# A change to a kernel

A Trainium2 kernel in raw Bass. Each change is traced through the code before it is run; then its result is given, and at the end why.

## The inputs

From the reference program:

~~~python
kernel_name = 'mk_seq_postln_d2_jaxref_r8_b3aab1'
~~~

The reference program's inputs, by name, type and shape:

~~~text
L0_attn_x: float32 [16, 256, 128]
L0_attn_W_state: float32 [128, 128]
L0_attn_b_state: float32 [128]
L0_attn_W_gate: float32 [128, 128]
L0_attn_b_gate: float32 [128]
L0_ffn_gate_w: float32 [8, 128]
L0_ffn_shared_gate: float32 [256, 128]
L0_ffn_shared_up: float32 [256, 128]
L0_ffn_shared_down: float32 [128, 256]
L0_ffn_r_gate: float32 [8, 256, 128]
L0_ffn_r_up: float32 [8, 256, 128]
L0_ffn_r_down: float32 [8, 128, 256]
L1_attn_Wq_w: float32 [128, 128]
L1_attn_Wq_b: float32 [128]
L1_attn_Wk_w: float32 [128, 128]
L1_attn_Wk_b: float32 [128]
L1_attn_Wv_w: float32 [128, 128]
L1_attn_Wv_b: float32 [128]
L1_attn_Wo_w: float32 [128, 128]
L1_attn_Wo_b: float32 [128]
L1_attn_Ww_w: float32 [16, 128]
L1_attn_Ww_b: float32 [16]
L1_attn_Wr_w: float32 [16, 128]
L1_attn_Wr_b: float32 [16]
L1_ffn_Wqkv: float32 [6, 128, 3072]
L1_ffn_q_scale: float32 [6, 64]
L1_ffn_k_scale: float32 [6, 64]
L1_ffn_Wo: float32 [6, 1024, 128]
L1_ffn_ln_g: float32 [6, 128]
L1_ffn_ln_b: float32 [6, 128]
L1_ffn_W1: float32 [6, 128, 682]
L1_ffn_b1: float32 [6, 682]
L1_ffn_W2: float32 [6, 341, 128]
L1_ffn_b2: float32 [6, 128]
~~~

## The kernel

This version passes the check below. Parts that the changes do not touch are left out, as marked.

~~~python
from contextlib import ExitStack
import numpy as np
# ... lines 3 to 8 stand in the diff
X_AX = mybir.AxisListType.X
P = 128
NB, NT, C = 16, 256, 128
NC, W = 8, 32
N = NB * W
DEPTH, HEADS, DH = 6, 16, 64
INNER = HEADS * DH
DI = 341
# ... lines 17 to 22 stand in the diff
        self.q, self.at, self.t = q, at, t
class Queue:
# ... lines 25 to 31 stand in the diff
        return tok
class Dmas:
    def __init__(self, sem):
        self.sem, self.n = sem, 0
def flat(after):
    for t in after:
        if isinstance(t, (list, tuple)):
            yield from flat(t)
        elif t is not None:
            yield t
# ... lines 42 to 44 left out
        for _, after in q.ops:
# ... lines 46 to 50 left out
        for n, at in enumerate(sorted(named[q])):
            value[(q, at)] = n + 1
    return value
def play(q, eng, value):
    seen = {}
    for i, (fn, after) in enumerate(q.ops):
# ... lines 57 to 60 left out
        for src, v in need.items():
            if seen.get(src, 0) < v:
                eng.wait_ge(src.sem, v)
                seen[src] = v
        ins = fn(eng)
        if (q, i) in value:
            ins.then_inc(q.sem, 1)
def take_turns(lanes, known):
# ... lines 69 to 72 left out
    while True:
        best = None
        for g in lanes:
# ... lines 76 to 79 left out
            for n in needs:
                if isinstance(n, Ring):
                    n = n.soonest()
                elif isinstance(n, tuple):
                    n = known.get(n, False)
                if n is False:
# ... lines 86 to 98 stand in the diff
            rank, q, needs = ahead[g]
            if rank >= best[1]:
                continue
            t = q.clock
            for n in needs:
# ... lines 104 to 106 left out
                    n = known.get(n, False)
                if n is False:
# ... lines 109 to 115 stand in the diff
class Ring:
    def __init__(self, bank, banks):
        self.bank, self.free_now, self.readers = bank, list(banks), {b: [] for b in banks}
    def when(self, b):
        return max([t.t for t in flat(self.readers[b])], default=0.0)
# ... lines 121 to 132 left out
    at, out = 0, {}
# ... lines 134 to 137 left out
KC, KC_N = columns([("ident", 128), ("center", 128), ("heads", 16), ("mean", 1), ("rank", 8), ("mask", 3 * 64)])
WA, WA_N = columns([("ws", 128), ("wg", 128), ("router", 8), ("sg", 256), ("su", 256), ("sd", 256),
                    ("eg", E * 256), ("eu", E * 256), ("ed", E * 256)])
WB, WB_N = columns([("wq", 128), ("wk", 128), ("ww", 128), ("wr", 128), ("wv", 8 * 128), ("wo", 128), ("perm", 8 * 128)])
BA, BA_N = columns([("bs", 1), ("bg", 1), ("bq", 1), ("bk", 1), ("bw", 1), ("br", 1), ("bv", 8), ("bo", 1)])
def program(nc, x_d, kc_d, wa_d, wb_d, ba_d, tab_d, qs_d, wqkv_d, wo_d, w1_d, w2_d, vec_d, out_d, keep_d):
    with ExitStack() as ctx:
        def sb(name, shape, dt=F32):
            return ctx.enter_context(nc.sbuf_tensor(name, shape, dt))
        def sem(name):
            return ctx.enter_context(nc.semaphore(name))
        bank = [ctx.enter_context(nc.psum_tensor(f"bank{i}", [P, 512], F32)) for i in range(8)]
        pe, dv, ac, po = (Queue(sem(n)) for n in ("s_pe", "s_dv", "s_ac", "s_po"))
        sp = Queue(sem("s_sp"))
        def size(ap):
            n = 1
            for d in ap.shape[1:]:
                n *= d
            return n
        def dma(group, out, in_, *after):
            group.n += 16
            k = sp(lambda e: e.dma_start(out, in_).then_inc(group.sem, 16) and None, 0.65, *after)
            return Tok(group, group.n, k.t + 2.0)
        def mm(out, l, r, *after, st=True, sp_=True):
# ... lines 162 to 167 stand in the diff
            return ac(lambda e: e.activation(out, in_, f, scale=scale, bias=bias), 0.06 + size(out) / 1200, *after)
        def tt(q, out, a, b, op, *after):
            n = size(out)
            return q(lambda e: e.tensor_tensor(out, a, b, op), 0.066 + n / 960 if q is dv else 0.1 + 0.00175 * n if n > 512 else 0.1 + 0.0021 * n, *after)
        def stt(out, a, s, b, op0, op1, *after):
            return dv(lambda e: e.scalar_tensor_tensor(out, a, s, b, op0, op1), 0.1 + size(out) / 960, *after)
        def ts(out, a, s1, s2, op0, op1, *after):
# ... lines 175 to 177 left out
            return dv(lambda e: e.tensor_scalar(out, a, s1, s2, op0, op1), cost, *after)
        def red(out, in_, op, *after):
            return dv(lambda e: e.tensor_reduce(out, in_, axis=X_AX, op=op), 0.066 + size(in_) / 960, *after)
        kc = sb("kc", [P, KC_N])
        ba = sb("ba", [P, BA_N])
        hb = sb("hb", [P, 3])
# ... lines 184 to 199 stand in the diff
        ss = sb("ss", [P, 2, 32])
        nw = sb("nw", [P, 2, 3, 32])
        qT = sb("qT", [P, 2, 8, P])
        S = sb("S", [P, 2, 1024])
# ... lines 204 to 207 left out
        mx = sb("mx", [P, 2, 2, 16])
        rs = sb("rs", [P, 2, 2, 16])
# ... lines 210 to 216 stand in the diff
        gg = sb("gg", [P, 3, N])
        hh = sb("hh", [P, 3, N])
        ident = kc[:, KC["ident"]]
        g_kc, g_wa, g_vec, g_keep, g_out = (Dmas(sem(n)) for n in ("d_kc", "d_wa", "d_vec", "d_keep", "d_out"))
        g_x = [Dmas(sem(f"d_x{i}")) for i in range(2)]
# ... lines 222 to 236 stand in the diff
            yield rank, dv, [k]
            k = dv(lambda e: e.tensor_scalar(y.bitcast(I32), t.bitcast(I32), -1.0, MAGIC, ALU.mult, ALU.add), n, k)
            for _ in range(3):
                yield rank, dv, [k]
                k = tt(dv, t, y, y, ALU.mult, k)
# ... lines 242 to 247 left out
        def layernorm(rank, ring, b, src, src_ready, last, busy):
            bc, bs = LN[b]
            yield rank, pe, [ring, src_ready]
            i, pb, free = ring.take()
            k = mm(pb[:, :], kc[:, KC["center"]], src, free, src_ready, t_kc)
            yield rank, ac, [k, busy]
            a1 = act(bc, pb[:, :], ACT.Copy, k, busy)
            a2 = act(bs, pb[:, :], ACT.Square, k, busy)
            ring.free(i, a1, a2)
            yield rank, pe, [ring, a2]
            i, pb, free = ring.take()
            for j in range(4):
                k = mm(pb[:, j:j + 1], bs[:, 128 * j:128 * j + 128], kc[:, KC["mean"]], a2, free)
            yield rank, dv, [k]
            k = ts(lv[:, b, :], pb[:, 0:4], 1e-5, None, ALU.add, None, k)
            ring.free(i, k)
            yield rank, dv, [k]
            k = yield from rsqrt(rank, lv[:, b, :], lr[:, b, 0, :], lr[:, b, 1, :], k)
            yield rank, pe, [ring, k]
            i, pb, free = ring.take()
            for j in range(4):
                k2 = mm(pb[:, 128 * j:128 * j + 128], lr[:, b, 0, j:j + 1].to_broadcast([P, P]), ident, k, free)
            yield rank, dv, [k2, a1]
            k = last(bc, pb[:, :], [k2, a1])
            ring.free(i, k)
            return k
        ringA = Ring(bank, range(8))
        V = lambda i: big0[:, 1024 + 512 * i:1536 + 512 * i]
        pP, tg, hist = V(0), V(1), [V(2), V(3)]
# ... lines 277 to 283 stand in the diff
        step_in = sb("step_in", [P, 2, NB])
        lg = sb("lg", [P, 4, 8])
# ... lines 286 to 288 left out
        Ar = sb("Ar", [P, 2, W])
# ... lines 290 to 292 left out
        t_zero = dv(lambda e: e.memset(zero[:, :], 0.0), 0.1)
        st = {}
        def K(when, *key):
            return key if when else None
        def recurrence():
            state = None
            for c in range(NC):
# ... lines 300 to 312 left out
                kg = act(tg, pb[:, :], ACT.Tanh, k, half, st.get(("u0", c - 1)), scale=0.5, bias=hb[:, 0:1])
# ... lines 314 to 329 left out
        def first_norm():
            for c in range(NC):
                yield c, dv, [("hist", c)]
                k1 = stt(rA, tg, 1.0, hist[c % 2], ALU.add, ALU.mult, st["hist", c], st["kg", c], st.get(("x1", c - 1)))
                st["u0", c] = k1
                yield c, dv, [k1]
                k2 = stt(rA, rA, 0.5, xin[c % 2], ALU.mult, ALU.add, k1)
                st["u1", c] = k2
                yield c, dv, [K(c >= 2, "x1_read", c - 2)]
                last = lambda xc, rstd, w: tt(dv, x1[c % 2], xc, rstd, ALU.mult, w, st.get(("x1_read", c - 2)))
# ... lines 340 to 346 stand in the diff
            for c in range(NC):
                x = x1[c % 2]
                yield c, pe, [("x1", c), ringA]
                ready = st["x1", c]
# ... lines 351 to 354 left out
                raw = pb[:, 0:32].rearrange("p (j e) -> p j e", e=8)
# ... lines 356 to 411 left out
        def experts():
            n_hm = 0
            for c in range(NC):
                x, ready = x1[c % 2], st.get(("x1", c))
                got = []
                for e in range(E):
# ... lines 418 to 422 left out
                    for n in range(4):
# ... lines 424 to 429 left out
                        got[n][2] = mm(got[n][1][:, :], wa[:, w0:w0 + 128], src, got[n][2] if e == 0 else None, k, st=(e == 0),
                                       sp_=(e == E - 1))
                    st["xe", e % 2] = got[3][2]
                kh = []
# ... lines 434 to 436 left out
                ia, acc, free = ringA.take()
# ... lines 438 to 441 left out
                for e in range(E):
                    for f in range(2):
# ... lines 444 to 447 left out
                        if f == 0:
                            k0 = k
# ... lines 450 to 463 left out
        def fast_weights():
            for c in range(NC):
                x = x2[c % 2]
                yield c, pe, [("x2", c)]
                ready = st["x2", c]
                done = st.get("fw_done")
# ... lines 470 to 485 stand in the diff
                    for j in range(4):
                        a = 16 * (4 * n + j)
                        k = mm(pb[:, a:a + 16], s[:, 128 * j:128 * j + 128], kc[:, KC["heads"]], w, free)
                nm, y, t = (sq[:, 0, 128 * n:128 * n + 128] for n in range(3))
# ... lines 490 to 494 left out
                wide = m2[:, :, :].rearrange("p a b -> p (a b)")
# ... lines 496 to 499 left out
                for n, (s, w, d) in enumerate(((q_s, kq, qn), (k_s, kk, kw))):
                    yield c, pe, [ringA, k]
                    i, pb, free = ringA.take()
                    for j in range(4):
                        a = 128 * (4 * n + j)
                        k2 = mm(pb[:, 128 * j:128 * j + 128], wide[:, a:a + 128], ident, k, free)
# ... lines 506 to 510 left out
                kn = stt(kw, tw, 1.0, kw, ALU.add, ALU.mult, kw_, out[1])
                yield c, pe, [ringA]
                ia, acc, acc_free = ringA.take()
                ahead = None
                for r in range(9):
                    nxt = None
# ... lines 517 to 524 stand in the diff
                        k = stt(pr, pb[:, :], ba[:, b1:b1 + 1], kw, ALU.add, ALU.mult, k, kn)
                        ringA.free(i, k)
                        yield c, dv, [k]
                        k = red(Ar[:, r % 2, :], pr.rearrange("p (s t) -> p t s", s=NB), ALU.add, k, st.get(("Ar", r % 2)))
                        z = zr[r % 2]
                        yield c, po, [k]
                        k = tt(po, bt(z), bt(qn), Ar[:, r % 2, :].unsqueeze(1).to_broadcast([P, NB, W]), ALU.mult, k, out[0],
                               st.get(("zr", r % 2)))
                        st["Ar", r % 2] = k
                        nxt = (r, z, k)
# ... lines 535 to 542 stand in the diff
                k = stt(tq, tq, 1.0, acc[:, :], ALU.add, ALU.mult, ka, kr_)
# ... lines 544 to 550 stand in the diff
                ringA.free(i, k)
                st["x2_read", c] = k
                last = lambda xc, rstd, w: tt(dv, Xr[:, c, :], xc, rstd, ALU.mult, w)
                k = st["x", c] = yield from layernorm(c, ringA, 2, rC, k, last, st.get(("x", c - 1)))
                dma(g_keep, keep_d[:, c, :], Xr[:, c, :], k)
        take_turns([recurrence(), first_norm(), router(), shared(), experts(), fast_weights()], st)
        print("ESTA", [round(q.clock) for q in (pe, dv, ac, po, sp)])
        phase = [Tok(q, len(q.ops) - 1, q.clock) for q in (pe, dv, ac, po)]
        t_keep = Tok(g_keep, g_keep.n, sp.clock + 2.0)
# ... lines 560 to 563 left out
        rg = Ring(bank, [0, 1, 2, 3])
        for b in rg.readers:
            rg.readers[b] = phase
        L = {}
        units = [(l, c) for l in range(DEPTH) for c in range(NC)]
        tiles = [(u, i) for u in range(len(units)) for i in range(4)]
        NG, NU = len(tiles), len(units)
# ... lines 571 to 591 stand in the diff
            edge = zero if c == 0 else halo[:, kind, :]
            yield rank, ac, list(flat(after))
            a = [act(dst[0:64, :], Xr[0:64, c, :], ACT.Copy, *after)]
            yield rank, ac, []
            a.append(act(d[64:128, :, 1:W], v[64:128, :, 0:W - 1], ACT.Copy, *after))
            yield rank, ac, []
            a.append(act(d[64:128, :, 0], edge[64:128, :], ACT.Copy, *after, L.get(("halo", kind)), t_zero))
            yield rank, ac, [a[-1]]
            L["halo", kind] = act(halo[64:128, kind, :], v[64:128, :, W - 1], ACT.Copy, *after, a[-1])
# ... lines 601 to 646 stand in the diff
                    L["sq", 4 * g + part] = kr
                    yield rank, po, [k2]
                    ka = tt(po, m1[:, part, :], m1[:, part, :], m2[:, s3, :], ALU.add, k1, k2)
# ... lines 650 to 660 stand in the diff
                    rows = 64 * par + 32 * (c % 2)
                    yield rank, sp, [kv, K(g >= 4, "av", g - 4)]
                    for b in range(4):
                        kd = dma(g_v[g % 4], V2[rows:rows + 32, 4 * i + b, :], vst[32 * b:32 * b + 32, par, :], kv, z1,
                                 L.get(("av", g - 4)))
# ... lines 666 to 675 stand in the diff
                k = ts(nm, ss[:, g % 2, :], 1e-24, None, ALU.max, None, kr, L.get(("nw", g % 2)))
                L["ss", g % 2] = k
                yield rank, dv, [k]
                k = yield from rsqrt(rank, nm, y, t, k)
                ready = []
                for part, ka in enumerate(prods):
                    o1 = m1[:, part, :].rearrange("p (h d) -> p h d", d=DH)
                    rb = y[:, 8 * part:8 * part + 8].unsqueeze(2).to_broadcast([P, 8, DH])
                    yield rank, po, [k, ka]
                    ready.append(tt(po, o1, o1, rb, ALU.mult, k, ka))
                    L["rot", g, part] = ready[-1]
                L["nw", g % 2] = ready[-1]
                L["rot", g] = ready
# ... lines 689 to 695 stand in the diff
                    yield rank, pe, [rg, ("rot", g, part)]
                    ib, pb, free = rg.take()
                    for j in range(4):
                        k = tr(pb[:, 128 * j:128 * j + 128], m1[:, part, 128 * j:128 * j + 128], free, L["rot", g, part])
                    L["m1", g, part] = k
                    if isk:
                        d = kT[:, 4 * h8:4 * h8 + 4, 4 * i:4 * i + 4, c % 2, :]
                        yield rank, ac, [k, z0, K(g >= 4, "sim", g - 4)]
                        for j in range(4):
                            a = act(d[:, j], pb[:, 128 * j:128 * j + 128].rearrange("p (b t) -> p b t", b=4), ACT.Copy, k, z0,
                                    L.get(("sim", g - 4)))
                    else:
                        yield rank, ac, [k, K(g >= 2, "sim", g - 2)]
                        a = act(qT[:, g % 2, 4 * h8:4 * h8 + 4, :], pb[:, :].rearrange("p (r t) -> p r t", r=4), ACT.Copy, k,
                                L.get(("sim", g - 2)))
                    rg.free(ib, a)
                    done.append(a)
                L["T", g] = done
# ... lines 714 to 720 stand in the diff
                S16 = S[:, s, :].rearrange("p (h k) -> p h k", h=16)
                yield rank, pe, [("T", g), K(g, "masked", g - 1)]
                for r in range(8):
                    for par in range(2):
                        rows = slice(64 * par, 64 * par + 64)
# ... lines 726 to 730 left out
                ka = []
                for par in range(2):
                    pv = bank[4 + par][:, :].rearrange("p (r k) -> p r k", r=8)
# ... lines 734 to 745 left out
                k = red(mx[:, s, 1, :], S16, ALU.add, kx)
                L["summed", g] = k
                yield rank, dv, [k]
# ... lines 749 to 755 stand in the diff
                    ib, pb, free = rg.take()
                    for j in range(4):
                        r = 4 * h + j
                        k = tr(pb[:, 128 * j:128 * j + 128], S[:, g % 2, 128 * r:128 * r + 128], free, L["exp", g])
                    yield rank, ac, [k, K(g, "av", g - 1)]
                    ko.append(act(P2[:, 4 * h:4 * h + 4, :], pb[:, :].rearrange("p (r t) -> p r t", r=4), ACT.Copy, k,
                                  L.get(("av", g - 1))))
                    rg.free(ib, ko[-1])
                yield rank, dv, [("summed", g)]
                L["S", g] = [k, L["summed", g]]
                L["P2", g] = ko
        def lane_d():
            for g, (u, i) in enumerate(tiles):
                s = g % 2
                ko = []
                yield g, pe, [("P2", g), ("v", g), K(g, "On", g - 1)]
                for r in range(8):
                    for par in range(2):
                        rows = slice(64 * par, 64 * par + 64)
                        for b in range(4):
                            k = mm(bank[6 + par][32 * b:32 * b + 32, 64 * r:64 * r + 64], P2[rows, r, 32 * b:32 * b + 32],
                                   V2[rows, 4 * i + b, 64 * r:64 * r + 64], L["P2", g], L["v", g], L.get(("On", g - 1)), z1)
                L["av", g] = k
                for par in range(2):
                    yield g, dv, [k, ("sum", g), K(g, "OnT", g - 1)]
                    o = On[:, 0, :].rearrange("p (r q d) -> p r q d", q=2, d=DH)[:, :, par, :]
                    rb = rs[:, s, 0, :].rearrange("p (r q) -> p q r", q=2)[:, par].unsqueeze(2).to_broadcast([P, 8, DH])
                    ko.append(tt(dv, o, bank[6 + par][:, :].rearrange("p (r d) -> p r d", d=DH), rb, ALU.mult, k, L["sum", g],
                                 L.get(("OnT", g - 1))))
                L["On", g] = ko
# ... lines 786 to 792 stand in the diff
                    for j in range(4):
                        r = 4 * h8 + j
                        k = tr(pb[:, 128 * j:128 * j + 128], On[:, 0, 128 * r:128 * r + 128], free, L["On", g])
                    yield rank, ac, [k, K(g >= 2, "OT_read", g - 2)]
                    a = act(OT[:, g % 2, 4 * h8:4 * h8 + 4, :], pb[:, :].rearrange("p (r t) -> p r t", r=4), ACT.Copy, k,
                            L.get(("OT_read", g - 2)))
                    rg.free(ib, a)
                    ko.append(a)
                L["OnT", g] = k
                L["OT", g] = ko
# ... lines 803 to 809 stand in the diff
                    k = mm(pb[:, 0:128], wo[:, r, :], OT[:, g % 2, r, :], free, L["OT", g], L["wo", l], st=(r == 0),
                           sp_=(r == 7))
                L["OT_read", g] = k
                L["wo_read", l] = k
                if i == 3 and c == NC - 1 and l + 1 < DEPTH:
                    load_rest(l + 1)
                xv = Xr[:, c, 128 * i:128 * i + 128]
                yield rank, dv, [k]
                k = tt(dv, xv, pb[:, 0:128], xv, ALU.add, k, L["xs", u], L["X", l - 1, c])
                rg.free(ib, k)
# ... lines 820 to 826 stand in the diff
                a = yield from shifted(rank, x2s[:, :], c, 1, ready, L.get("x2s_read"))
                def last(xc, rstd, w):
                    return tt(dv, xn[:, :], xc, rstd, ALU.mult, w, L.get("xn_read"))
                k = yield from layernorm(rank, rg, 0, x2s[:, :], a, last, L.get("ln"))
                L["x2s_read"] = L["ln"] = k
                yield rank, ac, [k]
# ... lines 833 to 877 stand in the diff
        block = ctx.enter_context(nc.Block())
        def play_dma(q, eng):
            seen = {}
            for fn, after in q.ops:
                for t in flat(after):
                    v = value[(t.q, t.at)] if isinstance(t.q, Queue) else t.at
                    if seen.get(t.q, 0) < v:
                        eng.wait_ge(t.q.sem, v)
# ... lines 886 to 888 left out
        def _(eng):
            play_dma(sp, eng)
        @block.tensor
        def _(eng):
            play(pe, eng, value)
        @block.vector
        def _(eng):
            play(dv, eng, value)
        @block.scalar
        def _(eng):
            play(ac, eng, value)
        @block.gpsimd
        def _(eng):
            play(po, eng, value)
def shape_constants():
    f = np.float32
    kc, perm = np.zeros((P, KC_N), f), np.zeros((P, 8 * P), f)
# ... lines 906 to 930 left out
    tabs = np.stack([8.0 * np.cos(fr) * sc, 8.0 * np.sin(fr) * sc * sign, np.cos(fr) / sc, np.sin(fr) / sc * sign])
    tabs = tabs.reshape(4, NC, W, DH).transpose(2, 0, 1, 3)
    return kc, perm, np.tile(tabs, (4, 1, 1, 1)).astype(f)
def kernel(**inputs):
# ... lines 935 to 938 left out
    kc, perm, tabs = shape_constants()
# ... lines 940 to 942 left out
    wa = np.zeros((P, WA_N), f)
# ... lines 944 to 950 left out
    wb = np.zeros((P, WB_N), f)
# ... lines 952 to 957 left out
    ba = np.zeros((P, BA_N), f)
# ... lines 959 to 963 left out
    B = lambda n: a["L1_ffn_" + n]
    swap = lambda s: np.concatenate([s[:, 32:], s[:, :32]], 1)
    qs = np.stack([B("q_scale"), swap(B("q_scale")), B("k_scale"), swap(B("k_scale"))], 1)
    qs = np.ascontiguousarray(np.broadcast_to(qs[:, None], (DEPTH, P, 4, DH)))
    wv = B("Wqkv")[:, :, 2 * INNER:].reshape(DEPTH, C, 8, 2, DH).transpose(0, 1, 3, 2, 4).reshape(DEPTH, C, INNER)
    wqkv = np.concatenate([B("Wqkv")[:, :, :2 * INNER], wv], 2)
    w2 = np.zeros((DEPTH, 3 * P, C), f)
    w2[:, :DI] = B("W2")
    vec = np.zeros((P, DEPTH, 9), f)
    for l in range(DEPTH):
        for n in range(2):
            for m, rows in enumerate(FB):
                vec[:rows, l, 3 * n + m] = B("b1")[l, DI * n + 128 * m:DI * n + 128 * m + rows]
# ... lines 977 to 983 stand in the diff
    nc = bacc.Bacc("TRN2", target_bir_lowering=False, num_devices=1)
    ins, args = {}, []
    for n, v in arrays.items():
# ... lines 987 to 995 left out
~~~

## The check

Each version is built for the chip and then run in the instruction-level simulator with its race detector on. The run must end, and the outputs must be finite and agree with the reference within bounds. A version can fail by a data race, a semaphore race, a deadlock, NaN or inf, wrong values, a read of memory that it has not written, or a refusal by the build. The simulator fills memory that was never written with NaN and refuses most reads of bytes that still belong to an earlier tile. The race detector takes semaphore waits and drains, with what follows from them, as order. Queue order serves between TensorE's matmuls and transposes, except in the row-tile case below; on another engine it does not order a compute instruction's write after an earlier compute instruction's read, whatever the distance. It also counts as data races, when nothing orders them, two engines on one PSUM bank and 32-partition quadrant, reads included; two matmuls from different row tiles of one tiling mode into one bank and quadrant; and two Pool instructions in which different Q7 cores both read or both write the same 16 partitions, the cores being counted from each operand's start partition. A wait on an engine's compute instruction covers its earlier compute instructions. Most reads of SBUF or PSUM bytes last written under another tensor's name are refused, padding included.

## Change 1, to the kernel above

~~~diff
--- before.py
+++ after.py
@@ -3,6 +3,7 @@
 import concourse.bass as bass
 from concourse import mybir
 F32 = mybir.dt.float32
+F32R = mybir.dt.float32r
 I32 = mybir.dt.int32
 ALU = mybir.AluOpType
 ACT = mybir.ActivationFunctionType
@@ -17,6 +18,7 @@
 FB = [128, 128, 85]
 E = 8
 MAGIC = 1597463007.0
+RANK = {"x": -4, "a": -3, "n": -2.5, "b": -2, "c": -1, "p": -0.5, "e": 0.5, "w": 1, "f": 5, "f1": 1, "f2": 2, "soon": 0.15}
 class Tok:
     __slots__ = ("q", "at", "t")
     def __init__(self, q, at, t):
@@ -25,7 +27,7 @@
     def __init__(self, sem):
         self.sem, self.ops, self.clock = sem, [], 0.0
     def __call__(self, fn, cost, *after):
-        start = max([self.clock] + [t.t + 0.1 for t in flat(after)])
+        start = max([self.clock] + [t.t + (0.13 if t.q is self else 0.2) for t in flat(after)])
         self.clock = start + cost
         tok = Tok(self, len(self.ops), self.clock)
         self.ops.append((fn, after))
@@ -86,13 +88,13 @@
                     t = None
                     break
                 for x in flat([n]):
-                    t = max(t, x.t + 0.1)
+                    t = max(t, x.t + (0.13 if x.q is q else 0.2))
             if t is not None and (best is None or (t, rank) < best[:2]):
                 best = (t, rank, g)
         if best is None:
             assert all(ahead[g] is None for g in lanes), [ahead[g] for g in lanes]
             return
-        soon = best[0] + 0.15
+        soon = best[0] + RANK["soon"]
         for g in lanes:
             if ahead[g] is None or g is best[2]:
                 continue
@@ -109,7 +111,7 @@
                     t = None
                     break
                 for x in flat([n]):
-                    t = max(t, x.t + 0.1)
+                    t = max(t, x.t + (0.13 if x.q is q else 0.2))
             if t is not None and t <= soon:
                 best = (t, rank, g)
         ahead[best[2]] = next(best[2], None)
@@ -162,6 +164,10 @@
             n, m = size(r), size(l)
             cost = 0.048 if m <= 64 else max(0.107, n * 2 * 2 / 2400)
             return pe(lambda e: e.matmul(out, l, r, start=st, stop=sp_), cost, *after)
+        def mm3(out, l, r, *after):
+            for n, (a, b) in enumerate(((0, 0), (1, 0), (0, 1))):
+                k = pe(lambda e, a=a, b=b, n=n: e.matmul(out, l[a], r[b], start=n == 0, stop=n == 2), size(r[b]) / 2400, *after)
+            return k
         def tr(out, in_, *after):
             return pe(lambda e: e.transpose(out, in_, kc[:, KC["ident"]]), 0.107, *after)
         def act(out, in_, f, *after, scale=1.0, bias=0.0):
@@ -184,16 +190,17 @@
         Xr = sb("Xr", [P, NC, N])
         big0 = sb("big0", [P, 8192])
         big1 = sb("big1", [P, 8192])
-        wqkv = sb("wqkv", [P, 2, 3 * INNER])
+        wqkv = sb("wqkv", [P, 2, 3 * INNER], F32R)
+        stage = sb("stage", [P, 2, 512])
         wo = sb("wo", [P, 8, 128])
-        w1 = sb("w1", [P, 2 * DI])
-        w2 = sb("w2", [P, 3, 128])
+        ffn = sb("ffn", [P, 2 * DI + 3 * 128])
+        w1, w2 = ffn[:, 0:2 * DI], ffn[:, 2 * DI:].rearrange("p (f n) -> p f n", f=3)
         vec = sb("vec", [P, DEPTH, 9])
-        tab = sb("tab", [P, 4, NC, DH])
-        qsb = sb("qsb", [P, 4, DH])
+        tab = sb("tab", [P, 2, 4, DH])
+        qsb = sb("qsb", [P, 2, 4, DH])
         halo = sb("halo", [P, 2, NB])
         zero = sb("zero", [P, NB])
-        xs = sb("xs", [P, 2, N])
+        xs = sb("xs", [P, 2, 2, N], F32R)
         sq = sb("sq", [P, 2, 512])
         m1 = sb("m1", [P, 4, 512])
         m2 = sb("m2", [P, 2, 512])
@@ -210,7 +217,6 @@
         x2s = sb("x2s", [P, N])
         lc = sb("lc", [P, N])
         ls = sb("ls", [P, N])
-        back = sb("back", [P, N])
         lv = sb("lv", [P, 3, 4])
         lr = sb("lr", [P, 3, 3, 4])
         xn = sb("xn", [P, N])
@@ -222,15 +228,22 @@
         g_back = [Dmas(sem(f"d_back{i}")) for i in range(2)]
         g_big = [Dmas(sem(f"d_wqkv{i}")) for i in range(2)]
         g_v = [Dmas(sem(f"d_v{i}")) for i in range(4)]
-        g_wo, g_ffn, g_tab = Dmas(sem("d_wo")), Dmas(sem("d_ffn")), Dmas(sem("d_tab"))
+        g_wo, g_ffn = Dmas(sem("d_wo")), Dmas(sem("d_ffn"))
+        g_tab = [Dmas(sem(f"d_tab{i}")) for i in range(2)]
+        g_qs = [Dmas(sem(f"d_qs{i}")) for i in range(2)]
         wa = big1
         t_kc = dma(g_kc, kc[:, :], kc_d)
         t_kc = dma(g_kc, ba[:, :], ba_d)
         t_x = []
         xin = [big0[:, 512 * i:512 * (i + 1)] for i in range(2)]
-        wb = wqkv[:, 1, :]
+        wb = {"wv": wo[:, :, :].rearrange("p a b -> p (a b)"), "perm": ffn[:, 0:1024],
+              "wo": tab[:, 0, 0:2, :].rearrange("p a b -> p (a b)")}
+        for n, name in enumerate(("wq", "wk", "ww", "wr")):
+            wb[name] = qsb[:, n // 2, 2 * (n % 2):2 * (n % 2) + 2, :].rearrange("p a b -> p (a b)")
+        back = stage[:, 0, :]
         dma(g_wa, wa[:, 0:WA_N], wa_d)
-        t_wa = dma(g_wa, wb[:, 0:WB_N], wb_d)
+        for name, ap in wb.items():
+            t_wa = dma(g_wa, ap, wb_d[:, WB[name]])
         def rsqrt(rank, a, y, t, *after):
             n = size(a) / 960 + 0.066
             k = dv(lambda e: e.tensor_scalar(t.bitcast(I32), a.bitcast(I32), 1, None, ALU.logical_shift_right), n, *after)
@@ -277,7 +290,7 @@
         x1, x2 = [V(4), V(5)], [V(6), V(7)]
         xe = [V(8), V(9)]
         hg = [V(10), V(11)]
-        kw, qn, zr = V(12), V(13), [xs[:, 0, :], xs[:, 1, :]]
+        kw, qn, zr = V(12), V(13), [stage[:, 0, :], stage[:, 1, :]]
         rA, rB, rC = S[:, 0, 0:512], S[:, 0, 512:1024], S[:, 1, 0:512]
         q_s, k_s, tw, tq = OT[:, 0, 0:4, :].rearrange("p a b -> p (a b)"), OT[:, 0, 4:8, :].rearrange("p a b -> p (a b)"), vst[:, 0, :], vst[:, 1, :]
         sqq, sqk = On[:, 0, 0:512], On[:, 0, 512:1024]
@@ -340,7 +353,7 @@
                 st["x1", c] = yield from layernorm(c, ringA, 0, rA, k2, last, st.get(("x1", c - 1)))
         masks = [qT[:, i, 4 * j:4 * j + 4, :].rearrange("p a b -> p (a b)") for i in range(2) for j in range(2)]
         masks += [ap[:, 4 * j:4 * j + 4, :].rearrange("p a b -> p (a b)") for ap in (P2, OT[:, 1]) for j in range(2)]
-        xp = back[:, :]
+        xp = sq[:, 1, :]
         hs, hf = hg, [x2s[:, :], xn[:, :]]
         hm = [m1[:, 3, :], gg[:, 2, :], hh[:, 2, :], m1[:, 2, :]]
         def router():
@@ -470,16 +483,16 @@
                 def project(w, f, out, scale, bias, extra=None):
                     yield c, pe, [ringA, ready]
                     i, pb, free = ringA.take()
-                    k = mm(pb[:, :], wb[:, w], x, free, ready)
+                    k = mm(pb[:, :], wb[w], x, free, ready)
                     yield c, ac, [k, done]
                     k1 = act(out, pb[:, :], f, k, done, half, scale=scale, bias=bias)
                     k2 = act(extra, pb[:, :], ACT.Square, k, done, scale=1.0, bias=bias) if extra is not None else None
                     ringA.free(i, k1, k2)
                     return k1, k2
-                kq, kq2 = yield from project(WB["wq"], ACT.Identity, q_s, 1.0, ba[:, BA["bq"]], sqq)
-                kk, kk2 = yield from project(WB["wk"], ACT.Identity, k_s, 1.0, ba[:, BA["bk"]], sqk)
-                kw_, _ = yield from project(WB["ww"], ACT.Tanh, tw, 0.5, hb[:, 1:2])
-                kr_, _ = yield from project(WB["wr"], ACT.Tanh, tq, 0.5, hb[:, 2:3])
+                kq, kq2 = yield from project("wq", ACT.Identity, q_s, 1.0, ba[:, BA["bq"]], sqq)
+                kk, kk2 = yield from project("wk", ACT.Identity, k_s, 1.0, ba[:, BA["bk"]], sqk)
+                kw_, _ = yield from project("ww", ACT.Tanh, tw, 0.5, hb[:, 1:2])
+                kr_, _ = yield from project("wr", ACT.Tanh, tq, 0.5, hb[:, 2:3])
                 yield c, pe, [ringA, kq2, kk2]
                 i, pb, free = ringA.take()
                 for n, (s, w) in enumerate(((sqq, kq2), (sqk, kk2))):
@@ -517,8 +530,8 @@
                     if r < 8:
                         yield c, pe, [ringA]
                         i, pb, free = ringA.take()
-                        v0 = WB["wv"].start + 128 * r
-                        k = mm(pb[:, :], wb[:, v0:v0 + 128], x, free, ready)
+                        v0 = 128 * r
+                        k = mm(pb[:, :], wb["wv"][:, v0:v0 + 128], x, free, ready)
                         pr = m1[:, r % 2, :]
                         yield c, dv, [k]
                         b1 = BA["bv"].start + r
@@ -535,8 +548,8 @@
                     if ahead is not None:
                         r0, z0_, k0 = ahead
                         yield c, pe, [k0]
-                        p0 = WB["perm"].start + 128 * r0
-                        ka = mm(acc[:, :], wb[:, p0:p0 + 128], z0_, k0, acc_free, st=(r0 == 0), sp_=(r0 == 7))
+                        p0 = 128 * r0
+                        ka = mm(acc[:, :], wb["perm"][:, p0:p0 + 128], z0_, k0, acc_free, st=(r0 == 0), sp_=(r0 == 7))
                         st["zr", r0 % 2] = ka
                     ahead = nxt
                 yield c, dv, [ka, kr_]
@@ -544,7 +557,7 @@
                 ringA.free(ia, k)
                 yield c, pe, [ringA, k]
                 i, pb, free = ringA.take()
-                k = mm(pb[:, :], wb[:, WB["wo"]], tq, free, k)
+                k = mm(pb[:, :], wb["wo"], tq, free, k)
                 st["fw_done"] = k
                 yield c, dv, [k]
                 k = stt(rC, pb[:, :], ba[:, BA["bo"]], x, ALU.add, ALU.add, k, ready, st.get(("x", c - 1)))
@@ -571,21 +584,12 @@
         t_vec = dma(g_vec, vec[:, :, :], vec_d)
         for c in range(NC):
             L["X", -1, c] = st["x", c]
-        def load_qkv(l):
-            L["wqkv", l] = dma(g_big[l % 2], wqkv[:, l % 2, :], wqkv_d[l], L.get(("qkv_read", l - 2)), phase)
         def load_rest(l):
-            L["wo", l] = dma(g_wo, wo[:, :, :], wo_d[l], L.get(("wo_read", l - 1)))
+            L["wo", l] = dma(g_wo, wo[:, :, :], wo_d[l], L.get(("wo_read", l - 1)), phase)
         def load_ffn(l):
-            w = L.get(("ffn_read", l - 1))
+            w = [L.get(("ffn_read", l - 1)), phase]
             dma(g_ffn, w1[:, :], w1_d[l], w)
             L["ffn", l] = dma(g_ffn, w2[:, :, :], w2_d[l], w)
-        def load_tables(l):
-            w = L.get(("tab_read", l - 1))
-            dma(g_tab, tab[:, :, :, :], tab_d, w)
-            k = dma(g_tab, qsb[:, :, :], qs_d[l], w)
-            for n in range(4):
-                L["tab", l] = tt(po, tab[:, n, :, :], tab[:, n, :, :], qsb[:, n, :].unsqueeze(1).to_broadcast([P, NC, DH]),
-                                 ALU.mult, k)
         def shifted(rank, dst, c, kind, *after):
             v = Xr[:, c, :].rearrange("p (b t) -> p b t", b=NB)
             d = dst.rearrange("p (b t) -> p b t", b=NB)
@@ -601,46 +605,83 @@
             return a + [L["halo", kind]]
         def lane_x():
             for u, (l, c) in enumerate(units):
+                rank = 4 * u + RANK["x"]
+                hi, lo = xs[:, u % 2, 0, :], xs[:, u % 2, 1, :]
+                wide = lambda ap: ap.rearrange("p (b t) -> p b t", b=NB)
+                v = wide(Xr[:, c, :])
+                edge = zero if c == 0 else halo[:, 0, :]
+                after = [L.get(("xs_read", u - 2)), L.get(("X", l - 1, c)), phase, L.get(("halo", 0)), t_zero]
+                parts = [(hi[0:64, :], lo[0:64, :], Xr[0:64, c, :]),
+                         (wide(hi)[64:128, :, 1:W], wide(lo)[64:128, :, 1:W], v[64:128, :, 0:W - 1]),
+                         (wide(hi)[64:128, :, 0], wide(lo)[64:128, :, 0], edge[64:128, :])]
+                ks = []
+                for h, d, src in parts:
+                    yield rank, ac, [("X", l - 1, c), K(u >= 2, "xs_read", u - 2)]
+                    after[1] = L["X", l - 1, c]
+                    k = act(h, src, ACT.Copy, after)
+                    yield rank, dv, [k]
+                    ks += [k, tt(dv, d, src, h, ALU.subtract, k, after)]
+                yield rank, ac, [ks[-1]]
+                L["halo", 0] = act(halo[64:128, 0, :], v[64:128, :, W - 1], ACT.Copy, ks)
+                L["xs", u] = ks + [L["halo", 0]]
+        def lane_weights():
+            n6 = 0
+            for l in range(DEPTH):
+                rank = 4 * NC * l - 3.5
+                for n in range(6):
+                    cols, raw = slice(512 * n, 512 * n + 512), stage[:, n6 % 2, :]
+                    yield rank, sp, [L.get(("stage", n6 % 2))]
+                    k = dma(g_big[n6 % 2], raw, wqkv_d[l, :, cols], L.get(("stage", n6 % 2)), phase)
+                    yield rank, ac, [k, K(l, "qkv_read", l - 1, n)]
+                    k1 = act(wqkv[:, 0, cols], raw, ACT.Copy, k, L.get(("qkv_read", l - 1, n)), phase)
+                    yield rank, dv, [k1]
+                    k2 = tt(dv, wqkv[:, 1, cols], raw, wqkv[:, 0, cols], ALU.subtract, k, k1, L.get(("qkv_read", l - 1, n)), phase)
+                    L["stage", n6 % 2] = [k1, k2]
+                    L["wqkv", l, n] = [k1, k2]
+                    n6 += 1
+        def lane_tables():
+            kq = None
+            for u, (l, c) in enumerate(units):
                 rank = 4 * u - 4
-                yield rank, ac, [("X", l - 1, c), K(u >= 2, "xs_read", u - 2)]
-                L["xs", u] = yield from shifted(rank, xs[:, u % 2, :], c, 0, L["X", l - 1, c], L.get(("xs_read", u - 2)), phase)
+                if c == 0:
+                    yield rank, sp, []
+                    kq = dma(g_qs[l % 2], qsb[:, l % 2, :, :], qs_d[l], L.get(("tab", u - 1)), phase)
+                yield rank, sp, [K(u >= 2, "tab_read", u - 2)]
+                k = dma(g_tab[u % 2], tab[:, u % 2, :, :], tab_d[c], L.get(("tab_read", u - 2)), phase)
+                yield rank, po, [k, kq]
+                L["tab", u] = tt(po, tab[:, u % 2, :, :], tab[:, u % 2, :, :], qsb[:, l % 2, :, :], ALU.mult, k, kq)
         def lane_a():
             for g, (u, i) in enumerate(tiles):
                 l, c = units[u]
-                rank = g - 3
-                if i == 0 and c == 0:
-                    if l == 0:
-                        load_qkv(0)
-                        load_rest(0)
-                        load_ffn(0)
-                    load_tables(l)
-                if i == 0 and c == 1 and l + 1 < DEPTH:
-                    load_qkv(l + 1)
-                xt = xs[:, u % 2, 128 * i:128 * i + 128]
-                wl = wqkv[:, l % 2, :]
+                rank = g + RANK["a"]
+                if g == 0:
+                    load_rest(0)
+                    load_ffn(0)
+                xt = [xs[:, u % 2, n, 128 * i:128 * i + 128] for n in range(2)]
                 prods = []
                 for part in range(4):
                     isk, h8 = part // 2, part % 2
-                    col = INNER * isk + 512 * h8
-                    yield rank, pe, [rg, ("xs", u), ("wqkv", l)]
+                    yield rank, pe, [rg, ("xs", u), ("wqkv", l, part)]
                     ib, pb, free = rg.take()
-                    k = mm(pb[:, :], xt, wl[:, col:col + 512], free, L["xs", u], L["wqkv", l])
+                    k = mm3(pb[:, :], xt, [wqkv[:, n, 512 * part:512 * part + 512] for n in range(2)], free, L["xs", u],
+                            L["wqkv", l, part])
+                    if i == 3 and c == NC - 1:
+                        L["qkv_read", l, part] = k
                     s3 = part % 2
                     yield rank, ac, [k, K(4 * g + part >= 2, "sq", 4 * g + part - 2)]
                     ks = act(sq[:, s3, :], pb[:, :], ACT.Square, k, L.get(("sq", 4 * g + part - 2)))
-                    ct, sn = tab[:, 2 * isk, c, :], tab[:, 2 * isk + 1, c, :]
+                    ct, sn = tab[:, u % 2, 2 * isk, :], tab[:, u % 2, 2 * isk + 1, :]
                     o1 = m1[:, part, :].rearrange("p (h d) -> p h d", d=DH)
                     o2 = m2[:, s3, :].rearrange("p (h d) -> p h d", d=DH)
                     pv = pb[:, :].rearrange("p (h d) -> p h d", d=DH)
-                    yield rank, dv, [ks, ("tab", l), K(g, "m1", g - 1, part)]
-                    k1 = tt(dv, o1, pv, ct.unsqueeze(1).to_broadcast([P, 8, DH]), ALU.mult, k, ks, L["tab", l],
+                    yield rank, dv, [ks, ("tab", u), K(g, "m1", g - 1, part)]
+                    k1 = tt(dv, o1, pv, ct.unsqueeze(1).to_broadcast([P, 8, DH]), ALU.mult, k, ks, L["tab", u],
                             L.get(("m1", g - 1, part)))
                     yield rank, dv, [L.get(("m2", s3))]
                     k2 = tt(dv, o2[:, :, 0:32], pv[:, :, 32:64], sn[:, 0:32].unsqueeze(1).to_broadcast([P, 8, 32]), ALU.mult,
                             L.get(("m2", s3)))
                     k2 = tt(dv, o2[:, :, 32:64], pv[:, :, 0:32], sn[:, 32:64].unsqueeze(1).to_broadcast([P, 8, 32]), ALU.mult)
                     rg.free(ib, ks, k2)
-                    L["tab_read", l] = k2
                     yield rank, dv, [K(g, "rot", g - 1)]
                     kr = red(ss[:, g % 2, 8 * part:8 * part + 8], sq[:, s3, :].rearrange("p (h d) -> p h d", d=DH), ALU.add, ks,
                              L.get(("ss", g % 2)))
@@ -650,11 +691,15 @@
                     L["m2", s3] = ka
                     prods.append(ka)
                 L["prods", g] = (kr, prods)
+                if i == 3:
+                    L["tab_read", u] = k2
                 for par in range(2):
-                    yield rank, pe, [rg]
+                    yield rank, pe, [rg, ("wqkv", l, 4 + par)]
                     ib, pb, free = rg.take()
                     col = 2 * INNER + 512 * par
-                    k = mm(pb[:, :], xt, wl[:, col:col + 512], free)
+                    k = mm3(pb[:, :], xt, [wqkv[:, n, col:col + 512] for n in range(2)], free, L["wqkv", l, 4 + par])
+                    if i == 3 and c == NC - 1:
+                        L["qkv_read", l, 4 + par] = k
                     yield rank, ac, [k, K(g, "v", g - 1)]
                     kv = act(vst[:, par, :], pb[:, :], ACT.Copy, k, L.get(("v", g - 1)))
                     rg.free(ib, kv)
@@ -666,10 +711,9 @@
                 L["v", g] = kd
                 if i == 3:
                     L["xs_read", u] = k
-                L["qkv_read", l] = k
         def lane_n():
             for g in range(NG):
-                rank = g - 2.5
+                rank = g + RANK["n"]
                 yield rank, dv, [("prods", g), K(g >= 2, "rot", g - 2)]
                 kr, prods = L["prods", g]
                 nm, y, t = (nw[:, g % 2, n, 0:32] for n in range(3))
@@ -689,7 +733,7 @@
         def lane_b():
             for g, (u, i) in enumerate(tiles):
                 l, c = units[u]
-                rank = g - 2
+                rank = g + RANK["b"]
                 done = []
                 for part in range(4):
                     isk, h8 = part // 2, part % 2
@@ -714,7 +758,7 @@
         def lane_c():
             for g, (u, i) in enumerate(tiles):
                 l, c = units[u]
-                rank = g - 1
+                rank = g + RANK["c"]
                 msk = kc[:, KC["mask"]].rearrange("p (v k) -> p v k", v=3)[:, 0 if c == 0 else 1 + c % 2, :]
                 s = g % 2
                 Sv = S[:, s, :].rearrange("p (r q k) -> p q r k", q=2, r=8)
@@ -749,7 +793,7 @@
                 L["sum", g] = dv(lambda e, s=s: e.reciprocal(rs[:, s, 0, :], mx[:, s, 1, :]), 0.2, k, L.get(("On", g - 2)))
         def lane_p():
             for g in range(NG):
-                rank = g - 0.5
+                rank = g + RANK["p"]
                 ko = []
                 for h in range(2):
                     yield rank, pe, [rg, ("exp", g)]
@@ -786,7 +830,7 @@
         def lane_e():
             for g in range(NG):
                 ko = []
-                rank = g + 0.5
+                rank = g + RANK["e"]
                 for h8 in range(2):
                     yield rank, pe, [rg, ("On", g)]
                     ib, pb, free = rg.take()
@@ -803,7 +847,7 @@
         def lane_w():
             for g, (u, i) in enumerate(tiles):
                 l, c = units[u]
-                rank = g + 1
+                rank = g + RANK["w"]
                 yield rank, pe, [rg, ("OT", g), ("wo", l)]
                 ib, pb, free = rg.take()
                 for r in range(8):
@@ -820,7 +864,7 @@
                 L["res", g] = k
         def lane_f():
             for u, (l, c) in enumerate(units):
-                rank = 4 * u + 5
+                rank = 4 * u + RANK["f"]
                 v = lambda n, rows=P, l=l: vec[0:rows, l, n:n + 1]
                 yield rank, ac, [("res", 4 * u + i) for i in range(4)]
                 ready = [L["res", 4 * u + i] for i in range(4)]
@@ -833,45 +877,45 @@
                 kn = act(xn[:, :], xn[:, :], ACT.Identity, k, t_vec, scale=v(7), bias=v(8))
                 kgs = []
                 for f, rows in enumerate(FB):
-                    yield rank + 1, pe, [rg, kn, ("ffn", l)]
+                    yield rank + RANK["f1"], pe, [rg, kn, ("ffn", l)]
                     ig, pg, free = rg.take()
                     kg = mm(pg[0:rows, :], w1[:, DI + 128 * f:DI + 128 * f + rows], xn[:, :], free, kn, L["ffn", l])
-                    yield rank + 1, ac, [kg]
+                    yield rank + RANK["f1"], ac, [kg]
                     kgs.append(act(gg[0:rows, f, :], pg[0:rows, :], ACT.Gelu, kg, L.get(("gg", f)), bias=v(3 + f, rows)))
                     rg.free(ig, kgs[-1])
                 kh = []
                 for f, rows in enumerate(FB):
-                    yield rank + 1, pe, [rg]
+                    yield rank + RANK["f1"], pe, [rg]
                     ia, pa, free = rg.take()
                     ka = mm(pa[0:rows, :], w1[:, 128 * f:128 * f + rows], xn[:, :], free)
-                    yield rank + 1, dv, [ka, kgs[f], L.get("hh_read")]
+                    yield rank + RANK["f1"], dv, [ka, kgs[f], L.get("hh_read")]
                     k = stt(hh[0:rows, f, :], pa[0:rows, :], v(f, rows), gg[0:rows, f, :], ALU.add, ALU.mult, ka, kgs[f],
                             L.get("hh_read"))
                     L["gg", f] = k
                     rg.free(ia, k)
                     kh.append(k)
                 L["xn_read"] = ka
-                yield rank + 2, pe, [rg, *kh]
+                yield rank + RANK["f2"], pe, [rg, *kh]
                 ib, pb, free = rg.take()
                 for f, rows in enumerate(FB):
                     k = mm(pb[:, :], w2[0:rows, f, :], hh[0:rows, f, :], free, kh, st=(f == 0), sp_=(f == 2))
                 L["hh_read"] = L["ffn_read", l] = k
                 if c == NC - 1 and l + 1 < DEPTH:
                     load_ffn(l + 1)
-                yield rank + 2, dv, [k]
+                yield rank + RANK["f2"], dv, [k]
                 k = stt(Xr[:, c, :], pb[:, :], v(6), Xr[:, c, :], ALU.add, ALU.add, k, a, ready)
                 rg.free(ib, k)
                 L["X", l, c] = k
                 if l == DEPTH - 1:
-                    kd = dma(g_back[c % 2], back[:, :], keep_d[:, c, :], t_keep, L.get("back"))
-                    yield rank + 2, dv, [k, kd]
-                    k = tt(dv, Xr[:, c, :], Xr[:, c, :], back[:, :], ALU.add, k, kd)
+                    kd = dma(g_back[c % 2], back, keep_d[:, c, :], t_keep, L.get("back"), L["stage", 0])
+                    yield rank + RANK["f2"], dv, [k, kd]
+                    k = tt(dv, Xr[:, c, :], Xr[:, c, :], back, ALU.add, k, kd)
                     L["back"] = k
                     end = lambda xc, rstd, w, c=c: tt(dv, Xr[:, c, :], xc, rstd, ALU.mult, w)
-                    k = yield from layernorm(rank + 2, rg, 0, Xr[:, c, :], k, end, L["ln"])
+                    k = yield from layernorm(rank + RANK["f2"], rg, 0, Xr[:, c, :], k, end, L["ln"])
                     L["ln"] = k
                     dma(g_out, out_d[:, c, :], Xr[:, c, :], k)
-        take_turns([lane_d(), lane_p(), lane_c(), lane_b(), lane_n(), lane_a(), lane_x(), lane_e(), lane_w(), lane_f()], L)
+        take_turns([lane_weights(), lane_tables(), lane_d(), lane_p(), lane_c(), lane_b(), lane_n(), lane_a(), lane_x(), lane_e(), lane_w(), lane_f()], L)
         sp(lambda e: None, 0.0, Tok(g_out, g_out.n, 0.0), Tok(g_keep, g_keep.n, 0.0))
         print("EST", [round(q.clock) for q in (pe, dv, ac, po, sp)])
         value = count_up([pe, dv, ac, po, sp])
@@ -977,7 +1021,7 @@
         vec[:, l, 6], vec[:, l, 7], vec[:, l, 8] = B("b2")[l], B("ln_g")[l], B("ln_b")[l]
     arrays = {
         "x": a["L0_attn_x"].reshape(NB, NC, W, C).transpose(3, 1, 0, 2).reshape(C, NC, N),
-        "kc": kc, "wa": wa, "wb": wb, "ba": ba, "tab": tabs, "qs": qs, "wqkv": wqkv,
+        "kc": kc, "wa": wa, "wb": wb, "ba": ba, "tab": tabs.transpose(2, 0, 1, 3), "qs": qs, "wqkv": wqkv,
         "wo": B("Wo").reshape(DEPTH, 8, 128, C).transpose(0, 2, 1, 3), "w1": B("W1"),
         "w2": w2.reshape(DEPTH, 3, P, C).transpose(0, 2, 1, 3), "vec": vec,
     }
~~~

### Trace

1. Hunks in order.
- F32R and RANK are added. The latency guesses in Queue and take_turns change, which moves emission order and can move which bank `Ring.take` picks.
- `mm3` issues three accumulating matmuls on PE.
- Buffers: wqkv is F32R [P,2,3072] as hi/lo. stage [P,2,512] is new. w1 and w2 become views of ffn (1066 columns). tab and qsb become [P,2,4,64]. xs becomes [P,2,2,512] F32R. back becomes `stage[:, 0, :]`.
- Semaphores: g_tab and g_qs are pairs. The front-phase weights `wb` are scattered over wo, ffn, tab and qsb, with seven DMAs on g_wa.
- zr moves to stage and xp to `sq[:, 1, :]`.
- load_qkv and load_tables give way to lane_weights and lane_tables. lane_x is rewritten. lane_a uses mm3 and keys per 512-column chunk. The final back load waits on `L["stage", 0]`. The host transposes tab.

2. Shapes of the wb views. wo gives 8*128 = 1024 = wv. `ffn[:, 0:1024]` fits in 682+384 = 1066. `tab[:, 0, 0:2, :]` is 128 columns. For wq..wr, n = 0..3, qsb gives (0,0:2), (0,2:4), (1,0:2), (1,2:4), which are disjoint. All seven names of WB occur. t_wa becomes 16*8 = 128, so a wait on it covers all eight loads. PE's first wait on t_wa lies in lines left out.

3. Are those views overwritten while the front phase still reads them? load_rest, load_ffn, the qs load, the tab load and the stage load all carry `phase`, which names the last operation of PE, DVE, ACT and Pool. PE's readings of wb and zr are covered. xs and wqkv have no printed front-phase user left. xp sits in sq[:,1], while the printed scratch `sq[:, 0, 128 * n:...]` for n in 0..2 stays in half 0. The first later write of sq waits on a PE product whose weights waited on phase. Other uses of sq in left-out lines cannot be seen.

4. lane_weights. l=0, n=0: the DMA fills slot 0; ACT writes hi after k; DVE writes lo = raw - hi after k and k1; stage slot 0 holds [k1,k2]. n=2 waits for both before refilling, so g_big[0] never has two loads in flight and both waiters of the old value have passed. At l=1, n=0, `K(l, "qkv_read", l - 1, n)` waits for the token set at i==3, c==7. That is the last PE reader of chunk 0, and its queue position covers all three matmuls of earlier tiles. ACT overwriting hi that DVE read in the previous layer is ordered through PE, which waited on `L["wqkv", l, part]` = [k1,k2]. The last layer, n6 = 30..35, works alike.

5. lane_x builds `after = [L.get(("xs_read", u - 2)), ...]` before its yield. Only `after[1]` is refreshed. For u=2 this preamble runs as soon as unit 1 is emitted, when xs_read(0) may not exist, so the entry can be None for good. Does ACT then overwrite xs slot 0 under PE? The yield still holds emission until xs_read(0) is known. lane_a sets it after tile 3's last V copy, `kv = act(vst..., k, ...)`, was put on ACT, and that k is the very token stored as xs_read. ACT therefore carries a wait on PE's k ahead of the new write. A semaphore wait at that place orders everything later on ACT. DVE's lo write waits on the hi copy and inherits it. The same holds for u=10 or u=47. The missing token is repaired by a wait, not by mere queue order.

6. Remaining lane_x accesses. `after[3]` takes the halo token of unit u-1, set by this same generator just before. The edge is read by ACT and DVE, and the halo write waits on `ks`, holding all six instructions. The residual in lane_w waits on `L["xs", u]`, which contains ks and the halo copy, so Xr is not changed under a reader. Each DVE subtraction has both inputs starting at partition 0 or both at 64, so the two-quadrant hang has no first member.

7. lane_tables. tab u waits for tab_read(u-2), DVE's last read of part 3 at i==3. DVE had waited on Pool's product, which had waited on the load: slot and semaphore are both settled. qs for l=2 waits on Pool's tab 15, behind every reading of qsb slot 0 for l=0 and the wait on its load. tabs is (P,4,NC,DH); transpose(2,0,1,3) gives (NC,P,4,DH), and tab_d[c] is [P,4,64]. The parts 0,1 (q) and 2,3 (k) match `2 * isk`.

8. mm3 computes hi*hi, lo*hi, hi*lo, with start only on the first and stop on the last, into one full 512-column bank of fp32 PSUM. One group owns the bank, so no other start clears its bits. Both operands are F32R, and their writers, an ACT Copy and a DVE subtract, have F32R outputs. The loads are F32 to F32, so no cast is asked of the SP queue. The dropped lo*lo term is second order. The Trainium skill does not say how many bits an F32R write keeps, but if the write rounds, lo recovers the difference.

9. Could the new schedule deadlock? Every token belongs to an operation appended earlier, so all queues follow one common order, SP included. In take_turns, layer l+1's weights need qkv_read(l,n), set in lane_a before it asks for them: no cycle. The new emission order also leaves every dependency checked above held by a token or by the wait of step 5.

10. The end. Back load at l=5: the unit's results need all six chunks of layer 5, so lane_weights has finished and `L["stage", 0]` is n6=34, the final use of slot 0. Consecutive loads wait on `L["back"]`, a DVE read of the old contents.

11. Space. Changes: stage +4096, back -2048, tab -6144, qsb +1024, xs +4096: net +1024 bytes. Printed or implied tensors: kc 1892, Xr 16384, big 65536, wqkv 24576, stage 4096, wo 4096, ffn 4264, vec 216, tab and qsb 4096, halo and zero 192, xs 8192, sq/m1/m2 16384, ss/nw 1024, qT and S 16384, P2/OT/On/vst about 20480, mx/rs 512, gg/hh 12288, x2s/lc/ls/xn 8192, small ones about 800. That is about 209,600 of about 212,800 bytes. It fits, with about 3 KiB over, though some declarations are left out.

12. Weighing. No fault was found that is certain. The riskiest new access is the hi write in xs slot u%2 with a possibly empty xs_read, closed by `kv = act(vst[:, par, :], pb[:, :], ACT.Copy, k, ...)`. What remains is the narrow space margin and the builder's treatment of F32R. The forecast is that the version passes.

Verdict before the run: it passes the check (chance of passing: 80 in 100).

### Result

The version passed the check.

## Why change 1 passed

A near version failed with a data race:

~~~text
RaceCondition: Serialization hazard (Pool instruction with Q7 core 4 reading SBUF partitions 64-79 then Pool instruction with Q7 core 0 reading SBUF partitions 64-79): the earlier instruction is Pool instruction #136 and engine Pool is only synchronized with Pool instructions through #133 when the current instruction issues; two Q7 cores both reading, or both writing, the same 16 SBUF partitions at the same time can corrupt data and hang the Pool engine (seen on trn2 hardware). Make the Pool engine wait for the earlier instruction's completion before it issues the current one.
Earlier instruction:
[cut]
~~~

From that version to this one:

~~~diff
--- before.py
+++ after.py
@@ -620,6 +620,6 @@
                     after[1] = L["X", l - 1, c]
                     k = act(h, src, ACT.Copy, after)
-                    yield rank, po, [k]
-                    ks += [k, tt(po, d, src, h, ALU.subtract, k, after)]
+                    yield rank, dv, [k]
+                    ks += [k, tt(dv, d, src, h, ALU.subtract, k, after)]
                 yield rank, ac, [ks[-1]]
                 L["halo", 0] = act(halo[64:128, 0, :], v[64:128, :, W - 1], ACT.Copy, ks)
~~~

The riskiest choice is the engine for the low half in `lane_x`. Its second and third parts use slices such as `wide(hi)[64:128, :, 1:W]`, so their operands start at partition 64. On Pool the Q7 cores are counted from the operand's start, so core 0 then reads partitions 64-79. In a full-height Pool product such as `tt(po, tab[:, u % 2, :, :], ...)`, core 4 reads those same partitions. The message states the deciding rule: two cores must not both read, or both write, the same 16 partitions unless Pool has waited for the earlier instruction.

The near version had `tt(po, d, src, h, ALU.subtract, k, after)`. Its message names exactly core 4 and then core 0 on 64-79, with Pool synchronized only through #133 when #136 mattered. The later instruction must be one of the start-64 subtractions: core 0 reads partitions 64-79 only from an operand that starts at 64, and the repair, which only moves these subtractions off Pool, passes. The earlier one is likely a full-height product. The first subtraction covers only partitions 0-63, so it cannot supply core 4. Neither `k`, an ACT token, nor `after` names the latest Pool instruction.

Here `ks += [k, tt(dv, d, src, h, ALU.subtract, k, after)]` puts the work on the Vector engine, which has no Q7 cores. The Pool operands printed in the passing kernel all start at partition 0, so equal partitions fall to equal cores.

The trace in hindsight. The forecast rested on steps 4 to 10, which close the slot, token and weight-chunk orders. Step 6 came closest to the near version's fault: it noted subtraction inputs starting "at partition 0 or both at 64", but tested only the Vector quadrant hang and did not ask what start 64 would mean on Pool, nor check the remaining Pool operands. The pass settles for the simulator the open doubts of step 8 (F32R values accurate enough and accepted) and step 11 (space), whose total rested partly on sizes whose declarations are not printed. Steps 2 and 3 also left hidden lines open: the first wait on `t_wa` and other users of `sq`. Nothing here was run on a chip.

To carry over. When an elementwise step on a 64:128 slice is placed on Pool or moved off it, count the Q7 cores from each operand's start partition, and look for a wait on the preceding Pool instructions that start elsewhere.
